# A change to a kernel

A Trainium2 kernel in raw Bass. Each change is traced through the code before it is run; then its result is given, and at the end why.

## The inputs

From the reference program:

~~~python
kernel_name = 'mk_early_fusion_d1_tok_img768_r4_c99640'
~~~

The reference program's inputs, by name, type and shape:

~~~text
x: float32 [16, 3, 96, 96]
txt: float32 [16, 77, 192]
L0_tok_proj_w: float32 [192, 768]
L0_tok_proj_b: float32 [192]
L0_tok_cls_token: float32 [1, 1, 192]
L0_tok_pos_embedding: float32 [1, 37, 192]
L0_attn_qkv_w: float32 [576, 192]
L0_attn_qkv_b: float32 [576]
L0_attn_proj_w: float32 [192, 192]
L0_attn_proj_b: float32 [192]
L0_attn_gate_w: float32 [8, 192]
L0_attn_lora_a: float32 [8, 192, 8]
L0_attn_lora_b: float32 [8, 8, 576]
L0_ffn_input_ids: int32 [1, 512]
L0_ffn_gate_w: float32 [192, 8]
L0_ffn_gate_bias: float32 [8]
L0_ffn_w1: float32 [8, 192, 768]
L0_ffn_w2: float32 [8, 768, 192]
L0_ffn_w3: float32 [8, 192, 768]
L0_ffn_w1s: float32 [192, 768]
L0_ffn_w2s: float32 [768, 192]
L0_ffn_w3s: float32 [192, 768]
~~~

## The kernel

This version passes the check below. Parts that the changes do not touch are left out, as marked.

~~~python
from contextlib import ExitStack
import concourse.bass as bass
from concourse import mybir
F32 = mybir.dt.float32
U32 = mybir.dt.uint32
I32 = mybir.dt.int32
ALU = mybir.AluOpType
ACT = mybir.ActivationFunctionType
AX = mybir.AxisListType
B, NPATCH, NTXT, D = 16, 36, 77, 192
NEMB = NPATCH + 1
N = NEMB + NTXT
T = B * N
KP = 768
H, HD, NG, NJ = 12, 16, 3, 4
E, R, I = 8, 8, 768
DC = D // 2
LIMIT = 10.0
SILU_LIMIT = 9.999546021312976
EPS = 1e-5
SCALE = HD ** -0.5
QG = NG * 128
QOFF, KOFF, VOFF, LOFF = 0, QG, 2 * QG, 2 * QG + D
NLG = E * R + E
NWA = LOFF + NLG
VW = HD + 1
P = 128
PP = D - P
MOST = -(-T // P)
TILES = (2 * T + E * (P - 1)) // P
SPARE = TILES + 1 - -(-2 * T // P)
LOADS = TILES + 1
ROW = D + 2
ID, WT = D, D + 1
HALF = I // 2
KH = HALF // P
LATE = 4
ET = -(-B * NPATCH // P)
GB = 2
GE = GB * E
FILL = -(-(GB * N + P) // P)
REGION = -(-(T - GB * N + FILL * P) // P) * P
C_ID, C_TRI, C_ONE, C_IOTA = 0, P, P + N, 2 * P + N
C_J = C_IOTA + GE
C_T = C_J + E * MOST
C_TT = C_T + LOADS * E
C_POW = C_TT + LOADS
C_TOK = C_POW + 3
C_FILL = C_TOK + B
C_REG = C_FILL + 1
C_BIAS = C_REG + E
C_ALL = C_BIAS + GE
def load_expert(queue, w1, w2, w3, w13, wdn, done, e):
    for src, at in ((w1, 0), (w3, I)):
        queue.dma_start(w13[0:DC, bass.ds(e + 1, 1), :].rearrange("p a (c m) -> p (a c) m", c=2)[:, :, at:at + I],
                        src[bass.ds(e, 1)].rearrange("a (c p) i -> p (a c) i", c=2)).then_inc(done, 16)
    queue.dma_start(wdn[:, bass.ds(e + 1, 1), :].rearrange("p a (k d) -> p (a k) d", d=D),
                    w2[bass.ds(e, 1)].rearrange("a (k p) d -> p (a k) d", p=P)).then_inc(done, 16)
def program(nc, patches, txt, proj_w, pos_rows, small, wa, bqk, bv, out_w, gate_w, consts, w1, w2, w3, w1s, w2s, w3s,
            acc, xs, emb):
    with ExitStack() as ctx:
        def sb(name, shape, dt=F32):
            return ctx.enter_context(nc.sbuf_tensor(name, shape, dt))
        def sem(name):
            return ctx.enter_context(nc.semaphore(name))
# ... lines 66 to 70 left out
        def lend(k, rows_, size):
            part = (late13, late2)[k][0:rows_, used[k]:used[k] + size]
            used[k] += size
            assert used[k] <= LATE * (4 * I, (I // P) * D)[k]
            return part
# ... lines 76 to 79 left out
        patch_sb = lend(0, P, 6 * B * NPATCH).rearrange("p (k m) -> p k m", k=6)
        wa_sb = lend(1, P, 2 * NWA).rearrange("p (c n) -> p c n", c=2)
        pw_sb = lend(1, P, 6 * D).rearrange("p (k d) -> p k d", k=6)
        pr_sb = lend(1, P, ET * D).rearrange("p (k d) -> p k d", k=ET)
# ... lines 84 to 95 left out
        h2 = [sb(f"h2{s}", [N, D]) for s in range(2)]
# ... lines 97 to 104 left out
        rt = sb("rt", [N, 18, GE])
# ... lines 106 to 124 left out
        emb_sb = lend(0, P, ET * D).rearrange("p (k d) -> p k d", k=ET)
        last_rows = [[xh[0], xh[1]], [xin[0][0:N, :], xin[1][0:N, :]]]
        clsrow = small_sb[:, D:2 * D]
        ps = ctx.enter_context(nc.psum_tensor("ps", [P, 8, 512], F32))
        ident = cst[:, C_ID:C_ID + P]
        LG, U, Z, Z2, Q, SP, SC, A, AM, M1, M2, PICK, RANK, TMP, W0, W1, W2, W3 = range(18)
        def bank(b):
            return ps[:, b, :]
        const_in, wa_in, w_shared, w_in = (sem(x) for x in ("const_in", "wa_in", "w_shared", "w_in"))
        h_in = [sem(f"h_in{s}") for s in range(2)]
        emb_ps, emb_done, emb_out, cls_done, ones_done = (sem(x) for x in ("emb_ps", "emb_done", "emb_out", "cls_done", "ones_done"))
        xT_ps, lora_ps, hgT_ps, q_ps, k_ps, v_ps = (sem(x) for x in ("xT_ps", "lora_ps", "hgT_ps", "q_ps", "k_ps", "v_ps"))
        s_ps, pT_ps, pv_ps, oT_ps, proj_ps = (sem(x) for x in ("s_ps", "pT_ps", "pv_ps", "oT_ps", "proj_ps"))
        x2T_ps, logit_ps = sem("x2T_ps"), sem("logit_ps")
        bn1, mv1, veps, rstd1, xn_done, xT_done = (sem(x) for x in ("bn1", "mv1", "veps", "rstd1", "xn_done", "xT_done"))
        gmax, gexp, grcp, hg_done, hgT_done = (sem(x) for x in ("gmax", "gexp", "grcp", "hg_done", "hgT_done"))
        q_done, k_done, v_done = sem("q_done"), sem("k_done"), sem("v_done")
        smax, ssub, p_done, pT_done = (sem(x) for x in ("smax", "ssub", "p_done", "pT_done"))
        ssum, o_done, oT_done, h2_done = sem("ssum"), sem("o_done"), sem("oT_done"), sem("h2_done")
        bn2, mv2, rstd2, x2_done, x2T_done, row_done = (sem(x) for x in ("bn2", "mv2", "rstd2", "x2_done", "x2T_done", "row_done"))
        sum_done = sem("sum_done")
        acc_out = [sem(f"acc_out{s}") for s in range(2)]
# ... lines 147 to 150 left out
        copied, weighted, scat1, scat2 = sem("copied"), sem("weighted"), sem("scat1"), sem("scat2")
        tables, fill_done, fill_out, spare_out = sem("tables"), sem("fill_done"), sem("fill_out"), sem("spare_out")
# ... lines 153 to 158 left out
        @block.sync
        def _(sp):
            def load_h(n, s):
                sp.dma_start(h[s][0:1, :], clsrow).then_inc(h_in[s], 16)
                sp.dma_start(h[s][1:NEMB, :], emb[bass.ds(n * NPATCH, NPATCH), :]).then_inc(h_in[s], 16)
                sp.dma_start(h[s][NEMB:N, :], txt[bass.ds(n, 1)].rearrange("a t d -> (a t) d")).then_inc(h_in[s], 16)
            sp.dma_start(cst[:, :], consts[:, :]).then_inc(const_in, 16)
            sp.dma_start(small_sb[:, :], small[:, :]).then_inc(const_in, 16)
            sp.dma_start(pw_sb, proj_w[:, :, :]).then_inc(const_in, 16)
            sp.dma_start(patch_sb, patches[:, :, :]).then_inc(const_in, 16)
            sp.dma_start(pr_sb, pos_rows[:, :, :]).then_inc(const_in, 16)
            for dst, src in ((wa_sb, wa), (gw_sb[:, :, :], gate_w), (ow_sb[:, :, :], out_w)):
                sp.dma_start(dst, src[:, :, :]).then_inc(wa_in, 16)
            sp.dma_start(bqk_sb[:, :], bqk[:, :]).then_inc(wa_in, 16)
            sp.dma_start(bv_sb[:, :], bv[:, :]).then_inc(wa_in, 16)
            sp.wait_ge(emb_done, ET)
            full = B * NPATCH // P
            sp.dma_start(emb[0:full * P, :].rearrange("(k p) d -> p k d", p=P), emb_sb[:, 0:full, :]).then_inc(emb_out, 16)
            sp.dma_start(emb[full * P:, :], emb_sb[0:B * NPATCH - full * P, full, :]).then_inc(emb_out, 16)
            sp.wait_ge(cls_done, 1)
            sp.wait_ge(emb_out, 32)
            load_h(0, 0)
            load_h(1, 1)
            sp.wait_ge(fill_done, 3)
            sp.dma_start(xs[E * REGION:, :].rearrange("(t p) c -> p t c", p=P),
                         filler[:, :].unsqueeze(1).broadcast_to([P, SPARE, ROW])).then_inc(spare_out, 16)
            sp.dma_start(acc[T:T + P, :], filler[:, 0:D]).then_inc(spare_out, 16)
            def store_sum(n, s):
                sp.wait_ge(sum_done, n + 1)
                sp.dma_start(acc[bass.ds(n * N, N), :], h2[s][:, :]).then_inc(acc_out[s], 16)
            def step(n, s, before, more):
                if before:
                    store_sum(n - 1, 1 - s)
                if more:
                    sp.wait_ge(h2_done, n + 1)
                    load_h(n + 2, s)
# ... lines 195 to 202 left out
            for e in range(E):
                first = sp.value_load(ftab[0:1, e:e + 1], min_val=e * REGION, max_val=e * REGION + T - GB * N)
                sp.dma_start(xs[bass.ds(first, FILL * P), :].rearrange("(t p) c -> p t c", p=P),
                             filler[:, :].unsqueeze(1).broadcast_to([P, FILL, ROW])).then_inc(fill_out, 16)
            sp.wait_ge(proj_ps, B)
            sp.wait_ge(emb_out, 32)
            sp.wait_ge(w_in, 48 * (E - LATE))
            with sp.Fori(E - LATE, E) as e:
                load_expert(sp, w1, w2, w3, w13, wdn, w_in, e)
            store_sum(B - 1, 1)
            def load_tile(t, s):
                row = sp.value_load(rtab[0:1, bass.ds(t, 1)], min_val=0, max_val=E * REGION + (SPARE - 1) * P)
                weights_in = sp.value_load(wtab[0:1, bass.ds(t, 1)], min_val=48 * (E - LATE), max_val=48 * E)
                sp.wait_ge(w_in, weights_in)
                sp.nop(nofuse=True)
                if not (isinstance(t, int) and t < 2):
                    sp.wait_ge(rxT_ps, t - 1)
                    sp.wait_ge(meta_done, t - 1)
                sp.nop(nofuse=True)
                sp.dma_start(xin[s][:, :], xs[bass.ds(row, P), :]).then_inc(x_in[s], 16)
            sp.wait_ge(tables, 1)
            sp.wait_ge(spare_out, 32)
            sp.wait_ge(fill_out, 16 * E)
            sp.wait_ge(scat1, 16 * B)
            sp.wait_ge(scat2, 16 * B)
            sp.wait_ge(w_in, 48 * (E - LATE))
            load_tile(0, 0)
            load_tile(1, 1)
            with sp.Fori(1, LOADS // 2) as i:
                load_tile(2 * i, 0)
                load_tile(2 * i + 1, 1)
            load_tile(LOADS - 1, 0)
            sp.wait_ge(acc_out[0], 8 * B)
            sp.wait_ge(acc_out[1], 8 * B)
            sp.wait_ge(x_in[0], 8 * (LOADS + 1))
            sp.wait_ge(x_in[1], 8 * (LOADS - 1))
            sp.wait_ge(y_out, 16 * TILES)
        @block.tensor
        def _(pe):
            mm = nc.tensor.matmul
            pe.wait_ge(const_in, 80)
            for t in range(ET):
                w = min(P, B * NPATCH - t * P)
                for k in range(6):
                    mm(bank(t)[0:w, 0:D], patch_sb[:, k, t * P:t * P + w], pw_sb[:, k, :], start=(k == 0), stop=False)
                mm(bank(t)[0:w, 0:D], cst[0:1, C_ONE:C_ONE + w], small_sb[:, 0:D], start=False, stop=True)\
                    .then_inc(emb_ps, 1)
            def transpose_x(n, s):
                pe.wait_ge(xn_done, n + 1)
                nc.tensor.transpose(bank(2)[:, 0:N], xh[s][:, 0:P], ident[0:N, 0:N])
                nc.tensor.transpose(bank(2)[0:PP, N:2 * N], xh[s][:, P:D], ident[0:N, 0:N]).then_inc(xT_ps, 1)
            def lora_down(n, s):
                pe.wait_ge(xT_done, 2 * n + 2)
                out = bank(2)[0:N, 2 * N:2 * N + NLG]
                mm(out, xT1[s][:, 0, :], wa_sb[:, 0, LOFF:NWA], start=True, stop=False)
                mm(out, xT1[s][0:PP, 1, :], wa_sb[0:PP, 1, LOFF:NWA], start=False, stop=True).then_inc(lora_ps, 1)
            def transpose_hg(n, s):
                pe.wait_ge(hg_done, n + 1)
                nc.tensor.transpose(bank(2)[:, 0:N], xh[s][:, P:2 * P], ident[0:N, 0:N]).then_inc(hgT_ps, 1)
# ... lines 262 to 275 left out
            def scores(n, s):
                pe.wait_ge(q_done, n + 1)
                pe.wait_ge(k_done, n + 1)
                for half in range(2):
                    if half == 1:
                        pe.wait_ge(v_done, n + 1)
                    for g in range(NG):
                        for j in (2 * half, 2 * half + 1):
                            at = slice(32 * j, 32 * j + HD)
                            last = mm(bank(j)[0:N, g * N:(g + 1) * N], qT[s][at, g * N:(g + 1) * N],
                                      kT[s][at, g * N:(g + 1) * N], start=True, stop=True)
                    last.then_inc(s_ps, 1)
            def transpose_p(n, s, half):
                pe.wait_ge(p_done, 2 * n + half + 1)
                for a in range(6 * half, 6 * half + 6):
                    last = nc.tensor.transpose(bank(a // 3)[0:N, (a % 3) * N:(a % 3 + 1) * N],
                                               prob[s][:, a * N:(a + 1) * N], ident[0:N, 0:N])
                last.then_inc(pT_ps, 1)
# ... lines 294 to 309 left out
            def transpose_o(n, s):
                pe.wait_ge(o_done, n + 1)
                for c in range(2):
                    last = nc.tensor.transpose(bank(1)[0:DC, c * N:(c + 1) * N], o[s][:, c * DC:(c + 1) * DC],
                                               ident[0:N, 0:N])
                last.then_inc(oT_ps, 1)
            def project(n, s):
                pe.wait_ge(oT_done, n + 1)
                out = bank(3)[0:N, 0:D]
                mm(out, oT[s][0:DC, 0, :], ow_sb[0:DC, 0, :], start=True, stop=False)
                mm(out, oT[s][0:DC + 1, 1, :], ow_sb[0:DC + 1, 1, :], start=False, stop=True).then_inc(proj_ps, 1)
            def transpose_x2(n, s):
                pe.wait_ge(x2_done, n + 1)
                for c in range(2):
                    last = nc.tensor.transpose(bank(6)[0:DC, c * N:(c + 1) * N], x2[s][:, c * DC:(c + 1) * DC],
                                               ident[0:N, 0:N])
                last.then_inc(x2T_ps, 1)
            def route(n, s):
                pe.wait_ge(x2T_done, n + 1)
                for c in range(2):
                    last = mm(bank(6)[0:N, 2 * N:2 * N + E], x2T[s][:, c, :], gw_sb[:, c, :], start=(c == 0), stop=(c == 1))
                last.then_inc(logit_ps, 1)
            def rank(g, b):
                pe.wait_ge(picks, g + 1)
                mm(bank(b)[0:N, 0:GE], cst[0:N, C_TRI:C_TRI + N], rt[:, PICK, :], start=True, stop=True)
                mm(bank(b)[0:N, GE:2 * GE], cst[0:N, C_ONE:C_ONE + N], rt[:, PICK, :], start=True, stop=True)\
                    .then_inc(rank_ps, 1)
            def shared_in(n, s, half, up):
                for c in range(2):
                    at = c * 2 * I + up * I + half * HALF
                    last = mm(bank(4 + up)[0:N, 0:HALF], x2T[s][:, c, :], w13[0:DC, 0, at:at + HALF],
                              start=(c == 0), stop=(c == 1))
                last.then_inc((g_ps, u_ps)[up], 1)
            def shared_turn(n, half):
                pe.wait_ge(hh_done, 2 * n + half + 1)
                if half == 0:
                    pe.wait_ge(logit_done, n + 1)
                for k in range(KH):
                    last = nc.tensor.transpose(bank(6)[:, k * N:(k + 1) * N], hbuf[half][0:N, k * P:(k + 1) * P],
                                               ident[0:N, 0:N])
                last.then_inc(hT_ps, 1)
            def shared_down(n, half):
                pe.wait_ge(hT_done, 2 * n + half + 1)
                if half == 0 and not (isinstance(n, int) and n == 0):
                    pe.wait_ge(sum_done, n)
                for k in range(KH):
                    kk = half * KH + k
                    last = mm(bank(7)[0:N, 0:D], hT[half][:, k, 0:N], wdn[:, 0, kk * D:(kk + 1) * D],
                              start=(kk == 0), stop=(kk == I // P - 1))
                if half == 1:
                    last.then_inc(y_ps, 1)
            def step(n, s, before, after, ranks, ranked):
# ... lines 362 to 398 left out
                if ranks is not None:
                    rank(ranks, 5)
            pe.wait_ge(wa_in, 80)
            pe.wait_ge(ones_done, 6)
            pe.wait_ge(emb_done, ET)
            transpose_x(0, 0)
            lora_down(0, 0)
            transpose_hg(0, 0)
            qkv(0, 0)
            step(0, 0, False, True, None, None)
            pe.wait_ge(w_shared, 48)
            step(1, 1, True, True, None, None)
            step(2, 0, True, True, None, None)
# ... lines 412 to 431 left out
            def x_transpose(t, s, times):
                pe.wait_ge(x_in[s], times)
                for c in range(2):
                    last = nc.tensor.transpose(ps[0:DC, 7, c * P:(c + 1) * P], xin[s][:, c * DC:(c + 1) * DC], ident)
                last.then_inc(rxT_ps, 1)
            def gate_up(e, s, half, up):
                for c in range(2):
                    at = c * 2 * I + up * I + half * HALF
                    last = mm(ps[:, 2 * up + half, 0:HALF], xT[s][:, c, :], w13[0:DC, e, at:at + HALF],
                              start=(c == 0), stop=(c == 1))
                last.then_inc((rg_ps, ru_ps)[up], 1)
            def h_transpose(t, half):
                pe.wait_ge(rhh_done, 2 * t + half + 1)
                for k in range(KH):
                    last = nc.tensor.transpose(ps[:, 4 + half, k * P:(k + 1) * P], hbuf[half][:, k * P:(k + 1) * P], ident)
                last.then_inc(rhT_ps, 1)
            def down(t, e, half):
                pe.wait_ge(rhT_done, 2 * t + half + 1)
                if half == 0 and not (isinstance(t, int) and t == 0):
                    pe.wait_ge(y_done, t)
                for k in range(KH):
                    kk = half * KH + k
                    last = mm(ps[:, 6, 0:D], hT[half][:, k, :], wdn[:, e, kk * D:(kk + 1) * D],
                              start=(kk == 0), stop=(kk == I // P - 1))
                if half == 1:
                    last.then_inc(ry_ps, 1)
            def tile(t, s, e, e_before, times):
                pe.wait_ge(rxT_done, t + 1)
                gate_up(e, s, 0, 0)
                h_transpose(t - 1, 1)
                gate_up(e, s, 0, 1)
                down(t - 1, e_before, 1)
                x_transpose(t + 1, 1 - s, times)
                gate_up(e, s, 1, 0)
                h_transpose(t, 0)
                gate_up(e, s, 1, 1)
                down(t, e, 0)
            def experts(t, n):
                _, e = nc.values_load_multi_w_load_instructions(
                    etab[0:1, bass.ds(t, n)], engines=(mybir.EngineType.PE,), min_val=0, max_val=E,
                    skip_runtime_bounds_check_because="the router writes 1 to E")
                return e
            x_transpose(0, 0, 16)
            e0, = experts(0, 1)
            pe.wait_ge(rxT_done, 1)
            gate_up(e0, 0, 0, 0)
            gate_up(e0, 0, 0, 1)
            x_transpose(1, 1, 16)
            gate_up(e0, 0, 1, 0)
# ... lines 481 to 492 left out
        def _(act):
            cp = nc.scalar.copy
            act.wait_ge(const_in, 80)
            act.wait_ge(wa_in, 80)
            for src, at in ((w1s, 0), (w3s, I)):
                act.dma_start(w13[0:DC, 0, :].rearrange("p (c m) -> p c m", c=2)[:, :, at:at + I],
                              src.rearrange("(c p) i -> p c i", c=2)).then_inc(w_shared, 16)
            act.dma_start(wdn[:, 0, :].rearrange("p (k d) -> p k d", d=D),
                          w2s.rearrange("(k p) d -> p k d", p=P)).then_inc(w_shared, 16)
            def x_copies(n, s):
                act.wait_ge(xT_ps, n + 1)
                cp(xT1[s][:, 0, :], bank(2)[:, 0:N]).then_inc(xT_done, 1)
                cp(xT1[s][0:PP, 1, :], bank(2)[0:PP, N:2 * N]).then_inc(xT_done, 1)
            def gate_exp(n, s):
                act.wait_ge(gmax, n + 1)
                nc.scalar.activation(st[s][:, 20:20 + E], bank(2)[0:N, 2 * N + E * R:2 * N + NLG], ACT.Exp,
                                     bias=st[s][:, 16:17], accum_out=st[s][:, 17:18]).then_inc(gexp, 1)
            def hg_copy(n, s):
                act.wait_ge(hgT_ps, n + 1)
                cp(xT1[s][:, 1, :], bank(2)[:, 0:N]).then_inc(hgT_done, 1)
            def p_exp(n, s, half):
                act.wait_ge(ssub, 2 * n + half + 1)
                part = prob[s][:, half * 6 * N:(half + 1) * 6 * N]
                nc.scalar.activation(part, part, ACT.Exp, scale=SCALE).then_inc(p_done, 1)
            def pT_copy(n, s, half):
                act.wait_ge(pT_ps, 2 * n + half + 1)
                cp(probT[s][:, half * 6 * N:(half + 1) * 6 * N].rearrange("p (b m) -> p b m", b=2),
                   ps[0:N, 2 * half:2 * half + 2, 0:3 * N]).then_inc(pT_done, 1)
            def oT_copy(n, s):
                act.wait_ge(oT_ps, n + 1)
                cp(oT[s][0:DC, :, :].rearrange("p c n -> p (c n)"), bank(1)[0:DC, 0:2 * N]).then_inc(oT_done, 1)
            def x2T_copy(n, s):
                act.wait_ge(x2T_ps, n + 1)
                cp(x2T[s][:, :, :].rearrange("p c n -> p (c n)"), bank(6)[0:DC, 0:2 * N]).then_inc(x2T_done, 1)
            def shared_tanh(n, half):
                act.wait_ge(g_ps, 2 * n + half + 1)
                nc.scalar.activation(gbuf[half][0:N, :], bank(4)[0:N, 0:HALF], ACT.Tanh, scale=0.5).then_inc(act_done, 1)
            def shared_turned(n, half):
                act.wait_ge(hT_ps, 2 * n + half + 1)
                nc.scalar.activation(hT[half][:, :, 0:N], bank(6)[:, 0:KH * N].rearrange("p (k n) -> p k n", k=KH),
                                     ACT.Copy, scale=0.5).then_inc(hT_done, 1)
            def group_exp(g):
                act.wait_ge(absl, g + 1)
                nc.scalar.activation(rt[:, U, :], rt[:, TMP, :], ACT.Exp, scale=-1.0).then_inc(uexp, 1)
            def step(n, s, before, after, group):
# ... lines 538 to 577 left out
            shared_tanh(B - 1, 0)
            act.wait_ge(row_done, B)
            for k in range(GB):
                for c in range(2):
                    cp(last_rows[k][c][:, 0:WT], rows[:, B - GB + k, 0:WT]).then_inc(staged, 1)
            shared_tanh(B - 1, 1)
            shared_turned(B - 1, 0)
            shared_turned(B - 1, 1)
            nc.scalar.activation(st[0][0:1, 30:31], cst[0:1, 0:1], ACT.Silu)
            def silu(t, half):
                act.wait_ge(rg_ps, 2 * t + half + 1)
                nc.scalar.activation(gbuf[half][:, :], ps[:, half, 0:HALF], ACT.Silu).then_inc(silu_done, 1)
            def hT_copy(t, half):
                act.wait_ge(rhT_ps, 2 * t + half + 1)
                cp(hT[half][:, :, :].rearrange("p k n -> p (k n)"), ps[:, 4 + half, 0:HALF]).then_inc(rhT_done, 1)
            def xT_copy(t, s):
                act.wait_ge(rxT_ps, t + 1)
                cp(xT[s][:, :, :].rearrange("p c n -> p (c n)"), ps[0:DC, 7, 0:2 * P]).then_inc(rxT_done, 1)
            def tile(t, s):
                silu(t, 0)
                hT_copy(t - 1, 1)
                xT_copy(t + 1, 1 - s)
                silu(t, 1)
                hT_copy(t, 0)
# ... lines 602 to 612 left out
        def _(pool):
            pool.wait_ge(const_in, 80)
            def rstd_of(n, s, mv, at, done, count):
                pool.wait_ge(mv, n + 1)
                pool.tensor_tensor(st[s][:, at:at + 1], st[s][:, at - 1:at], cst[0:N, C_POW + 2:C_POW + 3],
                                   ALU.add).then_inc(veps, 1)
                pool.wait_ge(veps, count)
                pool.tensor_tensor(st[s][:, at + 1:at + 2], st[s][:, at:at + 1], cst[0:N, C_POW:C_POW + 1],
                                   ALU.pow).then_inc(done, 1)
# ... lines 622 to 636 left out
            def square_root(g):
                pool.wait_ge(softp, g + 1)
                pool.tensor_tensor(rt[:, SC, :], rt[:, SP, :], cst[0:N, C_POW + 1:C_POW + 2].broadcast_to([N, GE]),
                                   ALU.pow).then_inc(root, 1)
            def step(n, s, after, out, group):
                if after:
                    rstd_of(n + 1, 1 - s, mv1, 8, rstd1, 2 * n + 2)
                if out is not None:
                    scatter(out, s)
                rstd_of(n, s, mv2, 12, rstd2, 2 * n + 3 if after else 2 * n + 2)
                pool.wait_ge(x2_done, n + 1)
                pool.nop(nofuse=True)
                pool.tensor_copy(rows[:, bass.ds(n, 1), 0:D], x2[s][:, :].unsqueeze(1)).then_inc(row_done, 1)
                if group is not None:
                    square_root(group)
# ... lines 652 to 666 left out
            scatter(g - 1, 1)
            pool.wait_ge(fill_out, 16 * E)
            pool.wait_ge(slots, g + 1)
            pool.wait_ge(weights, g + 1)
# ... lines 671 to 678 left out
            def add_rows(t, s):
                pool.wait_ge(meta_done, t + 1)
                pool.nop(nofuse=True)
                pool.tensor_copy(idx[s][:, :], meta[:, bass.ds(t, 1), 0]).then_inc(idx_done, 1)
                pool.wait_ge(idx_done, t + 1)
                pool.wait_ge(y_done, t + 1)
                if not (isinstance(t, int) and t == 0):
                    pool.wait_ge(y_out, 16 * t)
                pool.nop(nofuse=True)
                pool.indirect_dma_start(acc[:, :], bass.IndirectOffsetOnAxis(idx[s][:, 0:1], 0),
                                        yout[s][:, :], None, compute_op=ALU.add).then_inc(y_out, 16)
            pool.wait_ge(spare_out, 32)
            pool.wait_ge(acc_out[0], 8 * B)
            pool.wait_ge(acc_out[1], 8 * B)
            add_rows(0, 0)
            with pool.Fori(0, (TILES - 1) // 2) as i:
# ... lines 695 to 698 left out
        def _(dve):
            V = nc.vector
            V.memset(filler[:, 0:D], 0.0).then_inc(fill_done, 1)
            V.memset(filler[:, WT:WT + 1], 0.0).then_inc(fill_done, 1)
            for s in range(2):
                V.memset(oT[s][DC:DC + 1, 1, :], 1.0).then_inc(ones_done, 1)
                V.memset(va[s][:, :, HD:VW], 1.0).then_inc(ones_done, 1)
            dve.wait_ge(const_in, 80)
            V.tensor_copy(filler[:, ID:ID + 1], cst[:, C_FILL:C_FILL + 1]).then_inc(fill_done, 1)
            V.tensor_copy(rows[:, :, ID], cst[0:N, C_TOK:C_TOK + B]).then_inc(ones_done, 1)
            V.tensor_copy(run[:, :], cst[0:N, C_REG:C_REG + E]).then_inc(ones_done, 1)
            V.tensor_tensor(clsrow, clsrow, small_sb[:, 2 * D:3 * D], ALU.add).then_inc(cls_done, 1)
            for t in range(ET):
                w = min(P, B * NPATCH - t * P)
                dve.wait_ge(emb_ps, t + 1)
                V.tensor_tensor(emb_sb[0:w, t, :], bank(t)[0:w, 0:D], pr_sb[0:w, t, :], ALU.add).then_inc(emb_done, 1)
            def norm1(n, s, times):
                dve.wait_ge(h_in[s], times)
                V.bn_stats(st[s][:, 0:6], h[s][:, :]).then_inc(bn1, 1)
                dve.wait_ge(bn1, n + 1)
                dve.nop(nofuse=True)
                V.bn_aggr(st[s][:, 6:8], st[s][:, 0:6]).then_inc(mv1, 1)
            def norm1_end(n, s):
                dve.wait_ge(rstd1, n + 1)
                V.tensor_scalar(xh[s][:, 0:D], h[s][:, :], st[s][:, 6:7], st[s][:, 9:10], ALU.subtract, ALU.mult)\
                    .then_inc(xn_done, 1)
            def gate_max(n, s):
                dve.wait_ge(lora_ps, n + 1)
                V.tensor_reduce(st[s][:, 16:17], bank(2)[0:N, 2 * N + E * R:2 * N + NLG], AX.X, ALU.max, negate=True)\
                    .then_inc(gmax, 1)
            def gated(n, s):
                dve.wait_ge(gexp, n + 1)
                V.reciprocal(st[s][:, 18:19], st[s][:, 17:18]).then_inc(grcp, 1)
                dve.wait_ge(grcp, n + 1)
                V.scalar_tensor_tensor(xh[s][:, D:2 * P].rearrange("p (e r) -> p e r", r=R),
                                       bank(2)[0:N, 2 * N:2 * N + E * R].rearrange("p (e r) -> p e r", r=R), st[s][:, 18:19],
                                       st[s][:, 20:20 + E].unsqueeze(2).broadcast_to([N, E, R]),
                                       ALU.mult, ALU.mult).then_inc(hg_done, 1)
            def qk_bias(n, s, b):
                dst, done_ps, done = ((qT, q_ps, q_done), (kT, k_ps, k_done))[b - 1]
                dve.wait_ge(done_ps, n + 1)
                V.tensor_tensor(dst[s].rearrange("p (g m) -> p g m", g=NG),
                                bank(b)[:, 0:NG * N].rearrange("p (g m) -> p g m", g=NG),
                                bqk_sb[:, (b - 1) * NG:b * NG].unsqueeze(2).broadcast_to([P, NG, N]),
                                ALU.add).then_inc(done, 1)
            def v_bias(n, s):
                dve.wait_ge(v_ps, n + 1)
                V.tensor_tensor(va[s][:, :, 0:HD], bank(3)[0:N, 0:D].rearrange("p (h d) -> p h d", d=HD),
                                bv_sb[:, :].rearrange("p (h d) -> p h d", d=HD), ALU.add).then_inc(v_done, 1)
            def softmax(n, s, half):
                dve.wait_ge(s_ps, 2 * n + half + 1)
                sv = ps[0:N, 2 * half:2 * half + 2, 0:NG * N].rearrange("p j (g k) -> p j g k", g=NG)
                mx = smx[s][:, 6 * half:6 * half + 6].rearrange("p (j g) -> p j g", j=2)
                V.tensor_reduce(mx, sv, AX.X, ALU.max).then_inc(smax, 1)
                dve.wait_ge(smax, 2 * n + half + 1)
                V.tensor_tensor(prob[s][:, half * 6 * N:(half + 1) * 6 * N].rearrange("p (j g k) -> p j g k", j=2, g=NG),
                                sv, mx.unsqueeze(3).broadcast_to([N, 2, NG, N]), ALU.subtract).then_inc(ssub, 1)
            def attend_end(n, s):
                dve.wait_ge(pv_ps, n + 1)
                ov = bank(0)[0:N, 0:H * VW].rearrange("p (h d) -> p h d", d=VW)
                V.reciprocal(smx[s][:, H:2 * H], ov[:, :, HD]).then_inc(ssum, 1)
                dve.wait_ge(ssum, n + 1)
                V.tensor_tensor(o[s][:, :].rearrange("p (h d) -> p h d", d=HD), ov[:, :, 0:HD],
                                smx[s][:, H:2 * H].unsqueeze(2).broadcast_to([N, H, HD]), ALU.mult).then_inc(o_done, 1)
            def residual(n, s, times):
                if times is not None:
                    dve.wait_ge(acc_out[s], times)
                dve.wait_ge(proj_ps, n + 1)
                V.tensor_tensor(h2[s][:, :], bank(3)[0:N, 0:D], h[s][:, :], ALU.add).then_inc(h2_done, 1)
                dve.wait_ge(h2_done, n + 1)
                V.bn_stats(st[s][:, 0:6], h2[s][:, :]).then_inc(bn2, 1)
                dve.wait_ge(bn2, n + 1)
                dve.nop(nofuse=True)
                V.bn_aggr(st[s][:, 10:12], st[s][:, 0:6]).then_inc(mv2, 1)
            def norm2(n, s):
                dve.wait_ge(rstd2, n + 1)
                V.tensor_scalar(x2[s][:, :], h2[s][:, :], st[s][:, 10:11], st[s][:, 13:14], ALU.subtract, ALU.mult)\
                    .then_inc(x2_done, 1)
            def logit_copy(n, s):
                dve.wait_ge(logit_ps, n + 1)
                V.tensor_copy(rt[:, LG, s * E:(s + 1) * E], bank(6)[0:N, 2 * N:2 * N + E]).then_inc(logit_done, 1)
            def shared_gate(n, half):
                dve.wait_ge(act_done, 2 * n + half + 1)
                V.scalar_tensor_tensor(gbuf[half][0:N, :], gbuf[half][0:N, :], 1.0, bank(4)[0:N, 0:HALF],
                                       ALU.add, ALU.mult).then_inc(gs_done, 1)
            def shared_hidden(n, half):
                dve.wait_ge(u_ps, 2 * n + half + 1)
                V.tensor_scalar(ubuf[half][0:N, :], bank(5)[0:N, 0:HALF], -LIMIT, LIMIT, ALU.max, ALU.min)\
                    .then_inc(clip_done, 1)
                dve.wait_ge(gs_done, 2 * n + half + 1)
                dve.wait_ge(clip_done, 2 * n + half + 1)
                V.scalar_tensor_tensor(hbuf[half][0:N, :], gbuf[half][0:N, :], 2 * SILU_LIMIT, ubuf[half][0:N, :],
                                       ALU.min, ALU.mult).then_inc(hh_done, 1)
            def shared_sum(n, s):
                dve.wait_ge(y_ps, n + 1)
                dve.wait_ge(x2_done, n + 1)
                V.tensor_tensor(h2[s][:, :], bank(7)[0:N, 0:D], h2[s][:, :], ALU.add).then_inc(sum_done, 1)
            steps = [0]
            def link(g, ins):
                steps[0] += 1
                ins.then_inc(rstep, 1)
                dve.wait_ge(rstep, RSTEPS * g + steps[0])
            def rv(k):
                return rt[:, k, :].rearrange("p (n e) -> p n e", e=E)
            def over_e(a):
                return a.unsqueeze(2).broadcast_to([N, GB, E])
            iota = cst[0:N, C_IOTA:C_IOTA + GE]
            def absolute(g):
                V.scalar_tensor_tensor(rt[:, TMP, :], rt[:, LG, :], -1.0, rt[:, LG, :], ALU.mult, ALU.max).then_inc(absl, 1)
            def softplus_a(g):
                steps[0] = 0
                dve.wait_ge(uexp, g + 1)
                link(g, V.tensor_scalar(rt[:, Z, :], rt[:, U, :], 2.0, None, ALU.add))
                link(g, V.reciprocal(rt[:, Z, :], rt[:, Z, :]))
                link(g, V.tensor_tensor(rt[:, Z, :], rt[:, Z, :], rt[:, U, :], ALU.mult))
                link(g, V.tensor_tensor(rt[:, Z2, :], rt[:, Z, :], rt[:, Z, :], ALU.mult))
                link(g, V.tensor_scalar(rt[:, Q, :], rt[:, Z2, :], 1.0 / 17, 1.0 / 15, ALU.mult, ALU.add))
                link(g, V.tensor_tensor(rt[:, Q, :], rt[:, Q, :], rt[:, Z2, :], ALU.mult))
                for c in (13, 11, 9):
                    link(g, V.scalar_tensor_tensor(rt[:, Q, :], rt[:, Q, :], 1.0 / c, rt[:, Z2, :], ALU.add, ALU.mult))
            def softplus_b(g):
                for c in (7, 5, 3):
                    link(g, V.scalar_tensor_tensor(rt[:, Q, :], rt[:, Q, :], 1.0 / c, rt[:, Z2, :], ALU.add, ALU.mult))
                link(g, V.scalar_tensor_tensor(rt[:, Q, :], rt[:, Q, :], 1.0, rt[:, Z, :], ALU.add, ALU.mult))
                link(g, V.tensor_scalar(rt[:, Z, :], rt[:, LG, :], 0.0, None, ALU.max))
                V.scalar_tensor_tensor(rt[:, SP, :], rt[:, Q, :], 2.0, rt[:, Z, :], ALU.mult, ALU.add).then_inc(softp, 1)
            def choose(g, mask, col):
                link(g, V.tensor_reduce(rs[:, col, :], rv(A), AX.X, ALU.max))
                link(g, V.tensor_tensor(rv(mask), rv(A), over_e(rs[:, col, :]), ALU.is_ge))
                link(g, V.tensor_tensor(rt[:, mask, :], rt[:, mask, :], iota, ALU.mult))
                link(g, V.tensor_reduce(rs[:, col, :], rv(mask), AX.X, ALU.min))
                link(g, V.tensor_tensor(rv(mask), iota.rearrange("p (n e) -> p n e", e=E), over_e(rs[:, col, :]), ALU.is_equal))
            def first_choice(g):
                dve.wait_ge(root, g + 1)
                link(g, V.tensor_tensor(rt[:, A, :], rt[:, SC, :], cst[0:N, C_BIAS:C_BIAS + GE], ALU.add))
                choose(g, M1, 0)
                link(g, V.scalar_tensor_tensor(rt[:, A, :], rt[:, M1, :], -3.0e38, rt[:, A, :], ALU.mult, ALU.add))
            def second_choice(g):
                choose(g, M2, 1)
                V.tensor_tensor(rt[:, PICK, :], rt[:, M1, :], rt[:, M2, :], ALU.add).then_inc(picks, 1)
            def shares(g):
                if not (isinstance(g, int) and g == 0):
                    dve.wait_ge(weighted, 4 * g)
                link(g, V.tensor_tensor(rt[:, W0, :], rt[:, M1, :], rt[:, SC, :], ALU.mult))
                link(g, V.tensor_tensor(rt[:, W1, :], rt[:, M2, :], rt[:, SC, :], ALU.mult))
                link(g, V.tensor_reduce(rs[:, 2:4, :], rt[:, W0:W0 + 2, :].rearrange("p a (n e) -> p a n e", e=E), AX.X, ALU.add))
                link(g, V.tensor_tensor(rs[:, 4, :], rs[:, 2, :], rs[:, 3, :], ALU.add))
                link(g, V.tensor_scalar(rs[:, 4, :], rs[:, 4, :], 1e-6, None, ALU.max))
                link(g, V.reciprocal(rs[:, 4, :], rs[:, 4, :]))
                V.tensor_tensor(rs[:, 2:4, :], rs[:, 2:4, :], rs[:, 4, :].unsqueeze(1).broadcast_to([N, 2, GB]), ALU.mult)\
                    .then_inc(weights, 1)
            def rank_copy(g, b):
                dve.wait_ge(rank_ps, g + 1)
                V.tensor_copy(rt[:, W2:W2 + 2, :].rearrange("p a b -> p (a b)"), bank(b)[0:N, 0:2 * GE]).then_inc(rank_copied, 1)
            def place_rows(g, slot1=slots_of[0][0], slot2=slots_of[0][1], reused=True):
                dve.wait_ge(rank_copied, g + 1)
                if reused and not (isinstance(g, int) and g == 0):
                    dve.wait_ge(scat2, 32 * g)
                    dve.wait_ge(scat1, 32 * g)
                for k in range(GB):
                    part = slice(k * E, (k + 1) * E)
                    link(g, V.tensor_tensor(rt[:, RANK, part], rt[:, W2, part], run[:, :], ALU.add))
                    link(g, V.tensor_tensor(run[:, :], run[:, :], rt[:, W3, part], ALU.add))
                link(g, V.tensor_tensor(rt[:, W0, :], rt[:, M1, :], rt[:, RANK, :], ALU.mult))
                link(g, V.tensor_tensor(rt[:, W1, :], rt[:, M2, :], rt[:, RANK, :], ALU.mult))
                link(g, V.tensor_reduce(rs[:, 6:8, :], rt[:, W0:W0 + 2, :].rearrange("p a (n e) -> p a n e", e=E), AX.X, ALU.add))
                V.tensor_copy(slot1[:, :], rs[:, 6, :])
                V.tensor_copy(slot2[:, :], rs[:, 7, :]).then_inc(slots, 1)
            def step(n, s, before, after, times, stored, place, soft, pick):
# ... lines 868 to 872 left out
                if before:
                    logit_copy(n - 1, z)
                    if soft is not None:
                        dve.wait_ge(logit_done, n)
                        absolute(soft)
                    shared_gate(n - 1, 0)
                if after:
                    norm1(n + 1, z, times)
                if before:
                    shared_hidden(n - 1, 0)
                if after:
                    norm1_end(n + 1, z)
                if place is not None:
                    steps[0] = PLACED
                    shares(place)
                    place_rows(place)
                if soft is not None:
                    softplus_a(soft)
                if pick is not None:
                    steps[0] = SOFT
                    first_choice(pick)
                if before:
# ... lines 895 to 908 left out
                norm2(n, s)
                if after:
                    qk_bias(n + 1, z, 2)
                    v_bias(n + 1, z)
                if before:
                    shared_sum(n - 1, z)
            norm1(0, 0, 48)
            norm1_end(0, 0)
            gate_max(0, 0)
            gated(0, 0)
            qk_bias(0, 0, 1)
            qk_bias(0, 0, 2)
            v_bias(0, 0)
# ... lines 922 to 937 left out
            V.tensor_copy(ftab[:, :], run[0:1, :]).then_inc(fill_from, 1)
            logit_copy(B - 1, 1)
            dve.wait_ge(logit_done, B)
            absolute(last)
            softplus_a(last)
            softplus_b(last)
            shared_gate(B - 1, 0)
            shared_hidden(B - 1, 0)
            first_choice(last)
            second_choice(last)
            rank_copy(last, 0)
            place_rows(last, *slots_of[1], reused=False)
            shares(last)
            assert steps[0] == RSTEPS
            ends = [0]
            def then(ins):
                ends[0] += 1
                ins.then_inc(rstep, 1)
                dve.wait_ge(rstep, RSTEPS * (B // 2) + ends[0])
# ... lines 957 to 982 left out
            def hidden(t, half):
                dve.wait_ge(ru_ps, 2 * t + half + 1)
                V.tensor_scalar(ubuf[half][:, :], ps[:, 2 + half, 0:HALF], -LIMIT, LIMIT, ALU.max, ALU.min)\
                    .then_inc(rclip_done, 1)
                dve.wait_ge(rclip_done, 2 * t + half + 1)
                dve.wait_ge(silu_done, 2 * t + half + 1)
                V.scalar_tensor_tensor(hbuf[half][:, :], gbuf[half][:, :], SILU_LIMIT, ubuf[half][:, :],
                                       ALU.min, ALU.mult).then_inc(rhh_done, 1)
            def meta_copy(t, s, times):
                dve.wait_ge(x_in[s], times)
                V.tensor_copy(meta[:, bass.ds(t, 1), :], xin[s][:, ID:ROW].unsqueeze(1)).then_inc(meta_done, 1)
            def result(t, s):
                dve.wait_ge(ry_ps, t + 1)
                if not (isinstance(t, int) and t < 2):
                    dve.wait_ge(y_out, 16 * t - 16)
                V.tensor_scalar(yout[s][:, :], ps[:, 6, 0:D], meta[:, bass.ds(t, 1), 1], None, ALU.mult)\
                    .then_inc(y_done, 1)
# ... lines 1000 to 1003 left out
            def tile(t, s, times):
                hidden(t, 0)
                meta_copy(t + 1, 1 - s, times)
                result(t - 1, 1 - s)
                hidden(t, 1)
# ... lines 1009 to 1015 left out
SOFT = 14
PLACED = SOFT + 7 + 5
RSTEPS = PLACED + 6 + 7
def kernel(**inputs):
# ... lines 1020 to 1026 left out
    patches = x.transpose(1, 0, 2)
    proj_w = a["L0_tok_proj_w"].T.reshape(6, P, D).transpose(1, 0, 2)
# ... lines 1029 to 1031 left out
    def heads_apart(m):
        out = np.zeros((m.shape[0], LOFF), f32)
        for part in range(2):
            to = out[:, part * QG:(part + 1) * QG].reshape(-1, NG, NJ, 32)
            to[:, :, :, 0:HD] = m[:, part * D:(part + 1) * D].reshape(-1, NG, NJ, HD)
        out[:, VOFF:] = m[:, 2 * D:]
        return out
# ... lines 1039 to 1057 left out
    consts[:, C_IOTA:C_IOTA + GE] = np.tile(np.arange(E) - E, GB)
    consts[:, C_J:C_J + E * MOST] = np.tile(P * np.arange(MOST), E)
# ... lines 1060 to 1065 left out
    consts[:, C_BIAS:C_BIAS + GE] = np.tile(a["L0_ffn_gate_bias"], GB)
# ... lines 1067 to 1073 left out
    args = [nc.dram_tensor(k, v.shape, _mybir.dt.from_np(v.dtype), kind="ExternalInput").ap() for k, v in arrays.items()]
    args.append(nc.dram_tensor("acc", (T + P, D), F32, kind="ExternalOutput").ap())
    args.append(nc.dram_tensor("xs", (E * REGION + SPARE * P, ROW), F32, kind="Internal").ap())
    args.append(nc.dram_tensor("emb", (B * NPATCH, D), F32, kind="Internal").ap())
# ... lines 1078 to 1081 left out
~~~

## The check

Each version is built for the chip and then run in the instruction-level simulator with its race detector on. The run must end, and the outputs must be finite and agree with the reference within bounds. A version can fail by a data race, a semaphore race, a deadlock, NaN or inf, wrong values, a read of memory that it has not written, or a refusal by the build. The simulator fills memory that was never written with NaN and refuses most reads of bytes that still belong to an earlier tile.

## Change 1, to the kernel above

~~~diff
--- before.py
+++ after.py
@@ -130,9 +130,10 @@
         LG, U, Z, Z2, Q, SP, SC, A, AM, M1, M2, PICK, RANK, TMP, W0, W1, W2, W3 = range(18)
         def bank(b):
             return ps[:, b, :]
-        const_in, wa_in, w_shared, w_in = (sem(x) for x in ("const_in", "wa_in", "w_shared", "w_in"))
+        const_in, patch_in, wa_in, w_shared, w_in = (sem(x) for x in ("const_in", "patch_in", "wa_in", "w_shared", "w_in"))
         h_in = [sem(f"h_in{s}") for s in range(2)]
-        emb_ps, emb_done, emb_out, cls_done, ones_done = (sem(x) for x in ("emb_ps", "emb_done", "emb_out", "cls_done", "ones_done"))
+        emb_ps, emb_done, first_emb_out, emb_out = (sem(x) for x in ("emb_ps", "emb_done", "first_emb_out", "emb_out"))
+        cls_done, ones_done = sem("cls_done"), sem("ones_done")
         xT_ps, lora_ps, hgT_ps, q_ps, k_ps, v_ps = (sem(x) for x in ("xT_ps", "lora_ps", "hgT_ps", "q_ps", "k_ps", "v_ps"))
         s_ps, pT_ps, pv_ps, oT_ps, proj_ps = (sem(x) for x in ("s_ps", "pT_ps", "pv_ps", "oT_ps", "proj_ps"))
         x2T_ps, logit_ps = sem("x2T_ps"), sem("logit_ps")
@@ -162,27 +163,32 @@
                 sp.dma_start(h[s][0:1, :], clsrow).then_inc(h_in[s], 16)
                 sp.dma_start(h[s][1:NEMB, :], emb[bass.ds(n * NPATCH, NPATCH), :]).then_inc(h_in[s], 16)
                 sp.dma_start(h[s][NEMB:N, :], txt[bass.ds(n, 1)].rearrange("a t d -> (a t) d")).then_inc(h_in[s], 16)
+            sp.dma_start(pw_sb, proj_w[:, :, :]).then_inc(const_in, 16)
+            sp.dma_start(patch_sb[:, :, 0:P], patches[:, :, 0:P]).then_inc(const_in, 16)
             sp.dma_start(cst[:, :], consts[:, :]).then_inc(const_in, 16)
             sp.dma_start(small_sb[:, :], small[:, :]).then_inc(const_in, 16)
-            sp.dma_start(pw_sb, proj_w[:, :, :]).then_inc(const_in, 16)
-            sp.dma_start(patch_sb, patches[:, :, :]).then_inc(const_in, 16)
             sp.dma_start(pr_sb, pos_rows[:, :, :]).then_inc(const_in, 16)
+            sp.dma_start(patch_sb[:, :, P:], patches[:, :, P:]).then_inc(patch_in, 16)
             for dst, src in ((wa_sb, wa), (gw_sb[:, :, :], gate_w), (ow_sb[:, :, :], out_w)):
                 sp.dma_start(dst, src[:, :, :]).then_inc(wa_in, 16)
             sp.dma_start(bqk_sb[:, :], bqk[:, :]).then_inc(wa_in, 16)
             sp.dma_start(bv_sb[:, :], bv[:, :]).then_inc(wa_in, 16)
+            sp.wait_ge(emb_done, 1)
+            sp.dma_start(emb[0:P, :], emb_sb[:, 0, :]).then_inc(first_emb_out, 16)
+            sp.wait_ge(cls_done, 1)
+            sp.wait_ge(first_emb_out, 16)
+            assert 2 * NPATCH <= P
+            load_h(0, 0)
+            load_h(1, 1)
             sp.wait_ge(emb_done, ET)
             full = B * NPATCH // P
-            sp.dma_start(emb[0:full * P, :].rearrange("(k p) d -> p k d", p=P), emb_sb[:, 0:full, :]).then_inc(emb_out, 16)
+            sp.dma_start(emb[P:full * P, :].rearrange("(k p) d -> p k d", p=P), emb_sb[:, 1:full, :]).then_inc(emb_out, 16)
             sp.dma_start(emb[full * P:, :], emb_sb[0:B * NPATCH - full * P, full, :]).then_inc(emb_out, 16)
-            sp.wait_ge(cls_done, 1)
-            sp.wait_ge(emb_out, 32)
-            load_h(0, 0)
-            load_h(1, 1)
             sp.wait_ge(fill_done, 3)
             sp.dma_start(xs[E * REGION:, :].rearrange("(t p) c -> p t c", p=P),
                          filler[:, :].unsqueeze(1).broadcast_to([P, SPARE, ROW])).then_inc(spare_out, 16)
             sp.dma_start(acc[T:T + P, :], filler[:, 0:D]).then_inc(spare_out, 16)
+            sp.wait_ge(emb_out, 32)
             def store_sum(n, s):
                 sp.wait_ge(sum_done, n + 1)
                 sp.dma_start(acc[bass.ds(n * N, N), :], h2[s][:, :]).then_inc(acc_out[s], 16)
@@ -209,10 +215,15 @@
             sp.wait_ge(w_in, 48 * (E - LATE))
             with sp.Fori(E - LATE, E) as e:
                 load_expert(sp, w1, w2, w3, w13, wdn, w_in, e)
-            store_sum(B - 1, 1)
             def load_tile(t, s):
                 row = sp.value_load(rtab[0:1, bass.ds(t, 1)], min_val=0, max_val=E * REGION + (SPARE - 1) * P)
                 weights_in = sp.value_load(wtab[0:1, bass.ds(t, 1)], min_val=48 * (E - LATE), max_val=48 * E)
+                if isinstance(t, int) and t == 0:
+                    sp.wait_ge(spare_out, 32)
+                    sp.wait_ge(fill_out, 16 * E)
+                    sp.wait_ge(scat1, 16 * B)
+                    sp.wait_ge(scat2, 16 * B)
+                    sp.wait_ge(w_in, 48 * (E - LATE))
                 sp.wait_ge(w_in, weights_in)
                 sp.nop(nofuse=True)
                 if not (isinstance(t, int) and t < 2):
@@ -221,11 +232,6 @@
                 sp.nop(nofuse=True)
                 sp.dma_start(xin[s][:, :], xs[bass.ds(row, P), :]).then_inc(x_in[s], 16)
             sp.wait_ge(tables, 1)
-            sp.wait_ge(spare_out, 32)
-            sp.wait_ge(fill_out, 16 * E)
-            sp.wait_ge(scat1, 16 * B)
-            sp.wait_ge(scat2, 16 * B)
-            sp.wait_ge(w_in, 48 * (E - LATE))
             load_tile(0, 0)
             load_tile(1, 1)
             with sp.Fori(1, LOADS // 2) as i:
@@ -243,6 +249,8 @@
             pe.wait_ge(const_in, 80)
             for t in range(ET):
                 w = min(P, B * NPATCH - t * P)
+                if t == 1:
+                    pe.wait_ge(patch_in, 16)
                 for k in range(6):
                     mm(bank(t)[0:w, 0:D], patch_sb[:, k, t * P:t * P + w], pw_sb[:, k, :], start=(k == 0), stop=False)
                 mm(bank(t)[0:w, 0:D], cst[0:1, C_ONE:C_ONE + w], small_sb[:, 0:D], start=False, stop=True)\
@@ -584,6 +592,8 @@
             shared_turned(B - 1, 0)
             shared_turned(B - 1, 1)
             nc.scalar.activation(st[0][0:1, 30:31], cst[0:1, 0:1], ACT.Silu)
+            act.wait_ge(sum_done, B)
+            act.dma_start(acc[(B - 1) * N:T, :], h2[1][:, :]).then_inc(acc_out[1], 16)
             def silu(t, half):
                 act.wait_ge(rg_ps, 2 * t + half + 1)
                 nc.scalar.activation(gbuf[half][:, :], ps[:, half, 0:HALF], ACT.Silu).then_inc(silu_done, 1)
@@ -811,14 +821,16 @@
                 link(g, V.tensor_scalar(rt[:, Z, :], rt[:, U, :], 2.0, None, ALU.add))
                 link(g, V.reciprocal(rt[:, Z, :], rt[:, Z, :]))
                 link(g, V.tensor_tensor(rt[:, Z, :], rt[:, Z, :], rt[:, U, :], ALU.mult))
+            def series(g, odds):
+                for c in odds:
+                    link(g, V.scalar_tensor_tensor(rt[:, Q, :], rt[:, Q, :], 1.0 / c, rt[:, Z2, :], ALU.add, ALU.mult))
+            def softplus_b(g):
                 link(g, V.tensor_tensor(rt[:, Z2, :], rt[:, Z, :], rt[:, Z, :], ALU.mult))
                 link(g, V.tensor_scalar(rt[:, Q, :], rt[:, Z2, :], 1.0 / 17, 1.0 / 15, ALU.mult, ALU.add))
                 link(g, V.tensor_tensor(rt[:, Q, :], rt[:, Q, :], rt[:, Z2, :], ALU.mult))
-                for c in (13, 11, 9):
-                    link(g, V.scalar_tensor_tensor(rt[:, Q, :], rt[:, Q, :], 1.0 / c, rt[:, Z2, :], ALU.add, ALU.mult))
-            def softplus_b(g):
-                for c in (7, 5, 3):
-                    link(g, V.scalar_tensor_tensor(rt[:, Q, :], rt[:, Q, :], 1.0 / c, rt[:, Z2, :], ALU.add, ALU.mult))
+                series(g, (13, 11, 9))
+            def softplus_c(g):
+                series(g, (7, 5, 3))
                 link(g, V.scalar_tensor_tensor(rt[:, Q, :], rt[:, Q, :], 1.0, rt[:, Z, :], ALU.add, ALU.mult))
                 link(g, V.tensor_scalar(rt[:, Z, :], rt[:, LG, :], 0.0, None, ALU.max))
                 V.scalar_tensor_tensor(rt[:, SP, :], rt[:, Q, :], 2.0, rt[:, Z, :], ALU.mult, ALU.add).then_inc(softp, 1)
@@ -878,13 +890,14 @@
                     shared_gate(n - 1, 0)
                 if after:
                     norm1(n + 1, z, times)
-                if before:
-                    shared_hidden(n - 1, 0)
-                if after:
-                    norm1_end(n + 1, z)
                 if place is not None:
                     steps[0] = PLACED
                     shares(place)
+                if before:
+                    shared_hidden(n - 1, 0)
+                if after:
+                    norm1_end(n + 1, z)
+                if place is not None:
                     place_rows(place)
                 if soft is not None:
                     softplus_a(soft)
@@ -912,6 +925,8 @@
                     v_bias(n + 1, z)
                 if before:
                     shared_sum(n - 1, z)
+                if soft is not None:
+                    softplus_c(soft)
             norm1(0, 0, 48)
             norm1_end(0, 0)
             gate_max(0, 0)
@@ -941,6 +956,7 @@
             absolute(last)
             softplus_a(last)
             softplus_b(last)
+            softplus_c(last)
             shared_gate(B - 1, 0)
             shared_hidden(B - 1, 0)
             first_choice(last)
~~~

### Trace

1. The diff, hunk by hunk.
 - Semaphores: `patch_in` and `first_emb_out` are added.
 - - SP prologue: `patch_sb` loads in two parts, `emb` is stored in three parts, and `load_h(0, 0)`, `load_h(1, 1)` move ahead of `emb_done >= ET`. `emb_out >= 32` moves after the spare stores.
 - SP tail: `store_sum(B - 1, 1)` is removed. Five waits move into `load_tile`, for t == 0 only, after its two `value_load`s.
 - PE: `patch_in >= 16` at t == 1.
 - ACT: waits `sum_done >= B`, then stores `h2[1]` to `acc`, incrementing `acc_out[1]`.
 - DVE: softplus is cut in three (`softplus_a`, `_b`, `_c`). `shares` moves ahead of `shared_hidden`, and `softplus_c` goes to the end of `step` and into the tail.

2. Does `const_in` still reach 80 with the right contents? Its DMAs are `pw_sb`, `patch_sb[:, :, 0:P]`, `cst`, `small_sb`, `pr_sb`: five of 16, so 80. Every printed waiter asks for the full 80, so none can pass on a partial mixture. The rest of `patch_sb` (columns 128 to 575) counts on `patch_in`, with one DMA and one waiter at 16. PE at t = 0 reads columns 0:128. At t = 1 it waits, and tiles 1 to 4 read 128 to 575. All bytes are written before they are read.

3. `emb` in three parts. B*NPATCH = 576, `full` = 4, ET = 5. The first store takes rows 0:128 from `emb_sb[:, 0, :]` after `emb_done >= 1`. That value can only come from t = 0, since DVE issues one add per t in order, each with its own increment. The second store takes rows 128:512 from `emb_sb[:, 1:4, :]` (three blocks of 128), and the third takes rows 512:576 from 64 partitions of block 4. Both count on `emb_out`, 32 in all. Shapes agree.

4. Do the early `load_h` calls read only stored rows? n = 0 reads 0:36 and n = 1 reads 36:72, and both lie inside 0:128. SP waits `first_emb_out >= 16`, the whole of that single DMA; the Trainium skill's DMA page says that only the full 16 means that all data landed. `clsrow` is covered by `cls_done >= 1`, still ahead of the loads. `load_h(2, 0)` reads rows 72:108; it and all later ones are issued from `step`, after `sp.wait_ge(emb_out, 32)`. `h_in[0]` still gets 48 per load, as `norm1(0, 0, 48)` expects.

5. The lent memory. `patch_sb` and `emb_sb` lie in `late13`, which SP's Fori over experts 4 to 7 overwrites. Before it SP waits `proj_ps >= B` and `emb_out >= 32`, and it has waited `first_emb_out`. `proj_ps` comes from PE after PE waited `patch_in` and read `patch_sb`. So the split loads, the matmul reads and all three stores are finished before the overwrite.

6. The last sum store on ACT. Rows (B-1)*N = 1710 to T = 1824 make 114 rows, the height of `h2[1]`. `sum_done` reaches 16 only with `shared_sum(15)`, which writes `h2[1]`, so the DMA reads finished data. Could this increment satisfy an earlier wait on `acc_out[1]`? Odd n below 15 gives seven SP stores, 112. The visible partial waits are in `residual`, whose waits precede `shared_sum(15)` in DVE order, and the ACT DMA is issued only after that. The total is 8 * 16 = 128 = 8*B, the value that SP and Pool wait for. Pool's accumulating DMA into `acc` therefore still starts behind it.

7. Can ACT's new wait lock up? `sum_done >= 16` needs `y_ps` from PE, which needs `hT_done` from `shared_turned(B - 1, 1)`, already issued on ACT. What ACT does after the wait is expert work. The call `shared_sum(B - 1, 1)` is on a line left out, so could DVE place it behind `hidden(0, 0)`, which needs `silu_done`? The previous SP code blocked in `store_sum(B - 1, 1)` before any `load_tile`, so no expert input existed until that sum. DVE must therefore reach it before anything needing `x_in`, and that order is unchanged. This suspicion ends there.

8. SP's moved waits. `rtab` and `wtab` are now read after `tables >= 1` only. The five moved waits concern DMAs of filler, scatters and weights, none of which writes those tables; the table writes themselves are on lines left out. The x DMA of tile 0 still follows all five waits, which also protects `xin`, lent to `last_rows` until the scatters end. `load_tile(1, 1)` and the loop follow on the same queue. `t` is the integer 0 only in the first call.

9. Link counts. `softplus_a` has 3, `softplus_b` 3 + 3 = 6, `softplus_c` 3 + 2 = 5, together 14 = SOFT. `first_choice` 7 and `second_choice` 5 give 26 = PLACED. `shares` 6 and `place_rows` 4 + 3 = 7 give 39 = RSTEPS, so the tail assertion holds. In `step`, `shared_hidden` and `norm1_end`, now between `shares` and `place_rows`, contain no `link`, so `steps[0]` goes 26, 32, 39. `norm2`, `qk_bias`, `v_bias` and `shared_sum`, now ahead of `softplus_c`, contain none either. The existing `softplus_b` call in `step` lies on lines left out. With it the count goes 3, 9, 14 in program order; for g = 0 the last wait is 13 or 14 as issued (the final `softp` instruction is not a link), so a recount is needed.

10. Recount of step 9's end: `softplus_c` links three series terms, the Q*Z product and the max, reaching 9 + 5 = 14. The `softp` instruction carries no link. The waits therefore end at 14.

11. Data of the cut softplus. Z, Z2 and Q live across the gap; the functions printed in the gap touch no `rt` row. LG is read by `softplus_c` at the end of the step, and the next `logit_copy` is in the next DVE step. U is last read in `softplus_a`, and the next `group_exp` waits for a later `absl`. `shares(g)` reads SC before `softp` of the next group, and Pool's rewrite of SC waits on that.

12. Does the late `softp` close a cycle? Pool's `square_root` waits for it after giving `rstd2(n)` and copying the row. On DVE, what now precedes `softp` is `norm2(n)` (needs that `rstd2`), the biases and `shared_sum(n - 1)` (needs PE's `y_ps`). None needs Pool's `root`. DVE waits `root` only in `first_choice` afterwards.

13. Does `shares` ahead of `shared_hidden` close a cycle through `weighted >= 4 * g`? The scatter bodies are left out. In Pool's printed `step`, `scatter` follows only `rstd_of(n + 1)`, which needs `mv1` from `norm1(n + 1)`; DVE issues `norm1` before `shares`. That path needs nothing from `shared_hidden` or `norm1_end`. `rs[:, 2:4, :]` keeps its `weighted` guard, and W0/W1 are linked in `shares` before `place_rows` rewrites them.

14. Weighing up: no fault is found on the printed lines. The riskiest new access is ACT's store of `h2[1]`, closed by `act.wait_ge(sum_done, B)` and by the full counts on `acc_out[1]`. The residual risk sits in the unseen scatter and weighing lines. The forecast is a pass.

Verdict before the run: it passes the check (chance of passing: 90 in 100).

### Result

The version failed with a data race.

~~~text
PsumBankConflict: PSUM bank conflict (core 0): PE WRITE(ps) and the earlier DVE READ(ps) both use PSUM bank 7, partitions 0-31, and nothing orders them: the earlier instruction is DVE instruction #838 and engine PE is only synchronized with DVE instructions through #837.
Prior Instruction I-4081 : DVE TensorTensor wait:S[x2_done]>=16 out=[dt.float32@h21_set:[[192, 114], [1, 192]]] in=[dt.float32@ps_set+3584:[[4096, 114], [1, 192]], dt.float32@h21_set:[[192, 114], [1, 192]]] op=AluOpType.add  update:S[sum_done]++1
Current Instruction I-1470 :  PE Matmult wait:S[x_in0]>=16 out=[dt.float32@ps_set+3584:[[4096, 96], [1, 128]]] in=[dt.float32@cst_set:[[883, 128], [1, 128]], dt.float32@xin0_set:[[194, 128], [1, 96]]] start_tensor_calc=True stop_tensor_calc=True is_transpose=True tile_size=(128, 128) tile_position=(0, 0) 
~~~

## Trying a fix

The current instruction is PE's first transpose in `x_transpose(0, 0, 16)`, which writes bank 7 after `x_in0 >= 16`. The earlier one, DVE #838, is `shared_sum(B - 1, 1)`: it reads bank 7 and raises `sum_done`. Before the change, SP waited `sum_done >= B` in `store_sum(B - 1, 1)` ahead of the first x load, so `x_in` carried that order to PE. Removing that line cut it. SP's remaining waits do not order PE behind #838; ACT's new wait orders ACT alone, and PE's `rxT_done` wait comes after both transposes. PE needs `sum_done >= B` before its first bank 7 write. A wait on SP would also serve, but would hold the x loads that the change set free. `x_transpose(1, 1, 16)` follows on PE's queue, so one wait covers it.

~~~diff
--- before.py
+++ after.py
@@ -480,4 +480,5 @@
                     skip_runtime_bounds_check_because="the router writes 1 to E")
                 return e
+            pe.wait_ge(sum_done, B)
             x_transpose(0, 0, 16)
             e0, = experts(0, 1)
~~~

`sum_done` reaches 16 only when DVE #838 has completed, so the bank 7 read now precedes both transposes. A cycle is unlikely: `shared_sum(B - 1, 1)` needs `y_ps` from PE's last `shared_down`, which likely stands on the left-out lines before `x_transpose`, and it needs no expert input. No count changes. The remaining risk is a second race that this report hid, such as one on storage whose allocation is left out; a pass is expected. Chance of passing: 90 in 100.

The patched version passed the check.

The run confirms that PE's wait removes the race; not run on a chip. It cures the fault. It gives up the overlap of PE's first x transpose with the last shared sum, while the x load stays free of that sum. "Its first bank 7 write" is inexact: `shared_down` writes bank 7 earlier, and what is meant is the first such write after `shared_sum(B - 1, 1)`. "Likely" marks guesses at left-out lines.

## Why change 1 failed

The rule that decides the case is in the message, and the Trainium skill's PSUM page states it too: two engines that touch one bank and quadrant must be ordered, whatever the addresses. Before the change `sp.wait_ge(sum_done, n + 1)` in `store_sum(B - 1, 1)` protected these lines, through the x load behind it.

The fault could give wrong values on a chip: that page says that overlap raises `PSUM_COLLISION` and corrupts reads, and a PE write ahead of the read would replace the shared expert's result in partitions 0 to 95.

The trace in hindsight. Step 7 stopped short. It wrote that SP "blocked in `store_sum(B - 1, 1)` before any `load_tile`, so no expert input existed until that sum", which is exactly the lost protection, but used it only to exclude a deadlock. "That order is unchanged" can hold for DVE's own queue; the order between DVE's read and PE's write had gone. Step 14 was false: a fault does stand on the printed lines, the riskiest change was the lost order on bank 7 and not ACT's store, and the forecast of a pass was wrong.

Step 1 listed the removed `store_sum`, yet no step asked which PE write depended on its wait. `shared_sum` and `x_transpose` both name bank 7. PE's printed guard in `shared_down`, `pe.wait_ge(sum_done, n)`, reaches only 15 at the last image, and `x_transpose` waits for `x_in` alone. Those lines show the gap.

Step 6 covered ACT's DMA but not the PSUM reader behind the same semaphore. Step 9's "13 or 14" was unsettled; step 10's 14 is right.

To carry over. When a semaphore wait is removed from a queue or moved to another, list every later access that relied on it through the first queue, here a PE write to a PSUM bank reached through a DMA's semaphore, and find what still orders each one.
